# A change to a kernel

A Trainium2 kernel in raw Bass. Each change is traced through the code before it is run; then its result is given, and at the end why.

## The inputs

From the reference program:

~~~python
kernel_name = 'mk_prb_d1_jaxref_r4_b132f3'
~~~

The reference program's inputs, by name, type and shape:

~~~text
L0_attn_x: float32 [4, 2048, 256]
L0_attn_Wq: float32 [256, 1024]
L0_attn_bq: float32 [1024]
L0_attn_Wk: float32 [256, 1024]
L0_attn_bk: float32 [1024]
L0_attn_Wv: float32 [256, 1024]
L0_attn_bv: float32 [1024]
L0_attn_Wo: float32 [1024, 256]
L0_attn_bo: float32 [256]
L0_ffn_Wq: float32 [256, 256]
L0_ffn_routers: float32 [255, 256]
L0_ffn_leaf_keys: float32 [256, 256]
L0_ffn_leaf_values: float32 [256, 256]
L0_ffn_Wout_w: float32 [256, 256]
L0_ffn_Wout_b: float32 [256]
~~~

## The kernel

This version passes the check below.

~~~python
from contextlib import ExitStack
import concourse.bass as bass
from concourse import mybir
ALU = mybir.AluOpType
ACT = mybir.ActivationFunctionType
F32 = mybir.dt.float32
F32R = mybir.dt.float32r
P = 128
HEADS, D = 16, 64
PAIRS = HEADS // 2
TOK = 512
CH = TOK // P
AUG = D + 1
HALF = PAIRS // 2
EPS_ATTN = 1e-6
EPS_NORM = 1e-5
AHEAD = 1
FIRST_FILLS = (["xnT0", "xnT1"] + [f"V0c{c}" for c in range(CH)] + ["K0", "tree_out0", "Q0", "tree_out1",
                                                                  "gate0", "gate1"])
FILLS = []
for _p in range(PAIRS - 1):
    FILLS += [f"K{_p + 1}", f"Q{_p + 1}"]
    if _p < CH:
        FILLS.append(f"V1c{_p}")
    elif _p < CH + 2:
        FILLS.append(f"leafT{_p - CH}")
FILLS += ["xnT0", "xnT1"] + [f"V0c{c}" for c in range(CH)] + ["K0", "y0", "Q0", "y1", "gate0", "gate1"]
PER_BANK = len(FILLS) // 2
FIRST_PER_BANK = len(FIRST_FILLS) // 2
assert len(FILLS) % 2 == 0 and len(FIRST_FILLS) % 2 == 0
def bank_of(name):
    return FILLS.index(name) % 2
def count_of(name, g):
    return g * PER_BANK + (FIRST_PER_BANK + FILLS.index(name) // 2 + 1)
def count_before(name, g):
    return g * PER_BANK + (FIRST_PER_BANK + FILLS.index(name) // 2 + 1 - PER_BANK)
def first_count(name):
    return FIRST_FILLS.index(name) // 2 + 1
def attention_and_tree_layer(nc, x, Wq, bq, Wk, bk, Wv, bv, Wo, bo,
                             tree_Wq, routers, leaf_keys, leaf_values, Wout_w, Wout_b, out):
    batches, seq, hid = x.shape
    KT_ = hid // P
    MACROS = seq // TOK
    inner = HEADS * D
    leaves = leaf_values.shape[0]
    nodes = routers.shape[0]
    depth = leaves.bit_length() - 1
    LT = leaves // P
    assert KT_ == 2 and LT == 2 and nodes == leaves - 1 and Wq.shape[1] == inner
    x_rows = x.rearrange("b (t c p) d -> (b t) p c d", c=CH, p=P)
    out_rows = out.rearrange("b (t c p) d -> (b t) p c d", c=CH, p=P)
    with ExitStack() as ctx:
        def sb(name, shape, dt=F32):
            return ctx.enter_context(nc.sbuf_tensor(name, shape, dt))
        def sem(name):
            return ctx.enter_context(nc.semaphore(name))
        wq = sb("wq", [P, 2, KT_, inner], F32R)
        wk = sb("wk", [P, 2, KT_, inner], F32R)
        wv = sb("wv", [P, 2, KT_, inner], F32R)
        wo = sb("wo", [P, 2, PAIRS, hid], F32R)
        route = sb("route", [P, 2, KT_, leaves], F32R)
        tree_w = sb("tree_w", [P, 2, LT, hid], F32R)
        ident = sb("ident", [P, P])
        bias_rows = sb("bias_rows", [2 * PAIRS, P])
        neg_bias = sb("neg_bias", [P, 2 * PAIRS])
        bias_one = sb("bias_one", [P, 2 * PAIRS])
        bv_all = sb("bv_all", [P, inner])
        y_bias = sb("y_bias", [P, 2, hid])
        minus_half = sb("minus_half", [P, CH])
        x_in = sb("x_in", [P, CH, hid])
        y_buf = sb("y_buf", [P, 2, CH, hid])
        resid, y_tile = y_buf[:, 0], y_buf[:, 1]
        xn = sb("xn", [P, CH, hid])
        stats = sb("stats", [P, CH, 6])
        mean_var = sb("mean_var", [P, CH, 2])
        rstd = sb("rstd", [P, CH])
        xnT = sb("xnT", [P, 2, KT_, TOK], F32R)
        v_aug = sb("v_aug", [P, 2, CH, 2 * HALF * AUG])
        ffn_tok = sb("ffn_tok", [P, CH * leaves * 2 + CH * leaves // 2])
        gate = ffn_tok[:, 0:CH * leaves].rearrange("p (c n) -> p c n", c=CH)
        leaf_even = ffn_tok[:, CH * leaves:2 * CH * leaves].rearrange("p (c n) -> p c n", c=CH)
        leaf_odd = ffn_tok[:, 2 * CH * leaves:].rearrange("p (c n) -> p c n", c=CH)
        leafT = sb("leafT", [P, 2, LT, TOK], F32R)
        oT = sb("oT", [P, 2, PAIRS, TOK], F32R)
        kT = sb("kT", [P, 2, TOK])
        qT = sb("qT", [P, 2, TOK])
        ex = sb("ex", [P, 2, TOK])
        k_tok = sb("k_tok", [P, CH, P])
        k_split = sb("k_split", [P, 2, TOK], F32R)
        aT = sb("aT", [P, CH, 2, P])
        state = sb("state", [P, PAIRS, 2 * AUG])
        snap = sb("snap", [P, CH - 1, 2 * AUG])
        o_tok = sb("o_tok", [P, CH, P])
        den = sb("den", [P, 4])
        rden = sb("rden", [P, 4])
        with nc.sbuf_tensor("stage0", [P, KT_ * inner], F32) as stage0:
            pass
        q_split = sb("q_split", [P, 2, CH, 2, P], F32R)
        stage_of = {"wv": stage0[:, :], "wk": y_buf[:, :, :, :].rearrange("p a c d -> p (a c d)"),
                    "wq": v_aug[:, 1].rearrange("p c n -> p (c n)")[:, 0:KT_ * inner], "wo": stage0[:, :]}
        small = [ffn_tok[:, i * 2 * hid:(i + 1) * 2 * hid].rearrange("p (t n) -> p t n", t=2) for i in range(4)]
        routers_in, tree_wq_in, leaf_in, wout_in = small
        routersT = aT[:, 0:2].rearrange("p c h n -> p (c h n)").rearrange("p (t n) -> p t n", t=2)
        leafvT = aT[:, 2:4].rearrange("p c h n -> p (c h n)").rearrange("p (t n) -> p t n", t=2)
        woutT = k_tok[:, :, :].rearrange("p c n -> p (c n)").rearrange("p (t n) -> p t n", t=2)
        def bank(name):
            return ctx.enter_context(nc.psum_tensor(name, [P, 512], F32))
        work = [bank("work0"), bank("work1")]
        s_bank = [bank("s_first"), bank("s_second")]
        o_bank = [bank("o_first"), bank("o_second")]
        kv_bank = bank("kv_bank")
        tr_bank = bank("tr_bank")
        def w(name):
            return work[bank_of(name)]
        loaded = {n: sem(f"{n}_loaded") for n in ("wv", "wk", "wq", "wo", "small", "bias", "bcast")}
        x_loaded = sem("x_loaded")
        x_consumed = sem("x_consumed")
        ident_ready = sem("ident_ready")
        consts_ready = sem("consts_ready")
        ones_ready = sem("ones_ready")
        split_hi = sem("split_hi")
        split_done = sem("split_done")
        biasT_filled = sem("biasT_filled")
        bias_ready = sem("bias_ready")
        treeT_filled = sem("treeT_filled")
        treeT_ready = sem("treeT_ready")
        route_filled = sem("route_filled")
        route_hi = sem("route_hi")
        route_ready = sem("route_ready")
        pool_step = sem("pool_step")
        stats_step = sem("stats_step")
        moments_ready = sem("moments_ready")
        rstd_ready = sem("rstd_ready")
        xn_ready = sem("xn_ready")
        work_filled = [sem("work0_filled"), sem("work1_filled")]
        work_drained = [sem("work0_drained"), sem("work1_drained")]
        hi_ready = sem("hi_ready")
        relu_ready = sem("relu_ready")
        exp_ready = sem("exp_ready")
        k_hi = sem("k_hi")
        k_split_ready = sem("k_split_ready")
        q_zeroed = sem("q_zeroed")
        q_hi = sem("q_hi")
        q_split_ready = sem("q_split_ready")
        k_tr_filled = sem("k_tr_filled")
        k_tok_ready = sem("k_tok_ready")
        s_filled = sem("s_filled")
        s_copied = sem("s_copied")
        a_masked = sem("a_masked")
        kv_filled = sem("kv_filled")
        snap_step = sem("snap_step")
        snap_ready = sem("snap_ready")
        state_ready = sem("state_ready")
        state_reset = sem("state_reset")
        o_filled = sem("o_filled")
        den_step = sem("den_step")
        o_normed = sem("o_normed")
        o_tr_filled = sem("o_tr_filled")
        oT_hi = sem("oT_hi")
        oT_ready = sem("oT_ready")
        leaf_step = sem("leaf_step")
        leaf_ready = sem("leaf_ready")
        y_stored = sem("y_stored")
        def wait_apart(eng, semaphore, value):
            if isinstance(value, int):
                eng.wait_ge(semaphore, value)
                return
            eng.reg_mov(scratch[eng.engine], value)
            eng.wait_ge(ident_ready, 1)
            eng.wait_ge(semaphore, scratch[eng.engine])
        def passes(lhs, rhs):
            return ((lhs(0), rhs(0)), (lhs(0), rhs(1)), (lhs(1), rhs(0)))
        scratch = {eng.engine: eng.alloc_register("scratch") for eng in (nc.gpsimd, nc.vector, nc.tensor)}
        for eng in (nc.gpsimd, nc.vector, nc.tensor):
            eng.reg_mov(scratch[eng.engine], 0)
        block = ctx.enter_context(nc.Block())
        @block.sync
        def _(sp):
            sp.sem_inc(y_stored, AHEAD)
            sp.dma_start(x_in[:, :, :], x_rows[0]).then_inc(x_loaded, 16)
            for i, b in enumerate((bq, bk)):
                sp.dma_start(bias_rows[i * PAIRS:(i + 1) * PAIRS, :],
                             b.rearrange("(r n) -> r n", n=P)).then_inc(loaded["bias"], 16)
            for name, src in (("wv", Wv), ("wk", Wk), ("wq", Wq)):
                sp.dma_start(stage_of[name].rearrange("p (t n) -> p t n", t=KT_),
                             src.rearrange("(t p) n -> p t n", p=P)).then_inc(loaded[name], 16)
            sp.dma_start(bv_all[:, :], bv.partition_broadcast(P)).then_inc(loaded["bcast"], 16)
            sp.dma_start(y_bias[:, 0], bo.partition_broadcast(P)).then_inc(loaded["bcast"], 16)
            sp.dma_start(y_bias[:, 1], Wout_b.partition_broadcast(P)).then_inc(loaded["bcast"], 16)
            sp.wait_ge(consts_ready, 1)
            sp.dma_start(routers_in[:, 0], routers[0:P, :]).then_inc(loaded["small"], 16)
            sp.dma_start(routers_in[0:nodes - P, 1], routers[P:nodes, :]).then_inc(loaded["small"], 16)
            for dst, src in ((tree_wq_in, tree_Wq), (leaf_in, leaf_values), (wout_in, Wout_w)):
                sp.dma_start(dst, src.rearrange("(t p) n -> p t n", p=P)).then_inc(loaded["small"], 16)
            sp.wait_ge(split_done, 1)
            sp.dma_start(stage_of["wo"].rearrange("p (t n) -> p t n", t=PAIRS),
                         Wo.rearrange("(t p) n -> p t n", p=P)).then_inc(loaded["wo"], 16)
            def store(g):
                for i in range(2):
                    sp.wait_ge(work_drained[bank_of(f"y{i}")], count_of(f"y{i}", g))
                    sp.dma_start(out_rows[bass.ds(g, 1), :, 2 * i:2 * i + 2, :].rearrange("a p c d -> (a p) c d"),
                                 y_tile[:, 2 * i:2 * i + 2, :]).then_inc(y_stored, 16)
            last = batches * MACROS - 1
            with sp.Fori(0, last) as g:
                sp.wait_ge(x_consumed, g + 1)
                sp.dma_start(x_in[:, :, :], x_rows[bass.ds(g + 1, 1)].rearrange("a p c d -> (a p) c d"))\
                  .then_inc(x_loaded, 16)
                store(g)
            sp.wait_ge(x_consumed, last + 1)
            sp.dma_start(x_in[:, :, :], x_rows[0]).then_inc(x_loaded, 16)
            store(last)
            sp.wait_ge(y_stored, AHEAD + 32 * (last + 1))
            sp.wait_ge(x_loaded, 16 * (last + 2))
        @block.gpsimd
        def _(pool):
            pool.memset(routers_in[:, 1], 0.0).then_inc(consts_ready, 1)
            pool.memset(ident[:, :], 0.0).then_inc(pool_step, 1)
            pool.wait_ge(pool_step, 1)
            pool.affine_select(out=ident[:, :], in_=ident[:, :], compare_op=ALU.not_equal, fill=1.0, base=0,
                               pattern=[[-1, P]], channel_multiplier=1).then_inc(ident_ready, 1)
            pool.memset(minus_half[:, :], -0.5).then_inc(pool_step, 1)
            def ones(half):
                heads = v_aug[:, half].rearrange("p c (h e) -> p c h e", e=AUG)
                pool.memset(heads[:, :, :, D:AUG].rearrange("p c h e -> p c (h e)"), 1.0)\
                    .then_inc(ones_ready, 1)
            def inverse_deviation(count):
                wait_apart(pool, moments_ready, count)
                pool.tensor_scalar(rstd[:, :], mean_var[:, :, 1], EPS_NORM, None, ALU.add).then_inc(rstd_ready, 1)
                pool.wait_ge(rstd_ready, 2 * count - 1)
                pool.tensor_tensor(rstd[:, :], rstd[:, :], minus_half[:, :], ALU.pow).then_inc(rstd_ready, 1)
            pool.wait_ge(pool_step, 2)
            inverse_deviation(1)
            ones(0)
            pool.wait_ge(split_done, 3)
            ones(1)
            pool.wait_ge(treeT_ready, 3)
            pool.wait_ge(loaded["bcast"], 48)
            pool.tensor_tensor(y_bias[:, 0], y_bias[:, 0], y_bias[:, 1], ALU.add).then_inc(pool_step, 1)
            pool.wait_ge(pool_step, 3)
            LEVEL_STEPS = 2 * depth + 1
            def level(l, g):
                n = 1 << l
                bufs = (leaf_even, leaf_odd)
                src, dst = bufs[l % 2], bufs[(l + 1) % 2]
                kids = dst[:, :, 0:2 * n].rearrange("p c (n k) -> p c n k", k=2)
                left, right = kids[:, :, :, 0], kids[:, :, :, 1]
                g_l = gate[:, :, n - 1:2 * n - 1]
                wait_apart(pool, leaf_step, g * LEVEL_STEPS + 2 * l + 1)
                if l == 0:
                    pool.tensor_copy(right, g_l).then_inc(leaf_step, 1)
                    pool.tensor_scalar(left, g_l, -1.0, 1.0, ALU.mult, ALU.add).then_inc(leaf_step, 1)
                    return
                pool.tensor_tensor(right, src[:, :, 0:n], g_l, ALU.mult).then_inc(leaf_step, 1)
                pool.wait_ge(leaf_step, g * LEVEL_STEPS + 2 * l + 2)
                last = pool.tensor_tensor(left, src[:, :, 0:n], right, ALU.subtract)
                last.then_inc(leaf_step, 1)
            def unit(p, g):
                for i in range(2):
                    part = aT[:, 2 * i:2 * i + 2].rearrange("p c h n -> p (c h) n")
                    wait_apart(pool, s_copied, g * (2 * PAIRS) + (AHEAD + 2 * p + i + 1))
                    pool.affine_select(out=part, in_=part, compare_op=ALU.is_ge, fill=0.0, base=0,
                                       pattern=[[0, 4], [1, P]], channel_multiplier=-1).then_inc(a_masked, 1)
                if p == 0:
                    pool.wait_ge(work_drained[bank_of("y1")], count_before("y1", g))
                    pool.wait_ge(x_loaded, g * 16 + 16)
                    pool.tensor_tensor(resid, x_in[:, :, :],
                                       y_bias[:, 0].unsqueeze(1).to_broadcast([P, CH, hid]), ALU.add)\
                        .then_inc(x_consumed, 1)
                    for i in range(2):
                        wait_apart(pool, work_drained[bank_of(f"gate{i}")], count_before(f"gate{i}", g))
                    pool.tensor_scalar(gate, gate, 0.5, 0.5, ALU.mult, ALU.add).then_inc(leaf_step, 1)
                if p < CH:
                    for l in range(p * depth // CH, (p + 1) * depth // CH):
                        level(l, g)
                if p == CH:
                    inverse_deviation(g + 2)
            with pool.Fori(0, batches) as b:
                with pool.Fori(0, MACROS) as m:
                    g = pool.snap(b * MACROS + m)
                    for p in range(PAIRS):
                        unit(p, g)
        @block.scalar
        def _(act):
            def split(name, dst, count):
                act.wait_ge(loaded[name], 16)
                act.activation(dst[:, 0].rearrange("p t n -> p (t n)"), stage_of[name], ACT.Copy)\
                   .then_inc(split_hi, 1)
            def hi_of_work(name, count, dst, n_cols=TOK):
                act.wait_ge(work_filled[bank_of(name)], count)
                act.activation(dst, w(name)[:, 0:n_cols], ACT.Copy).then_inc(hi_ready, 1)
            def exponential(name, count, done):
                kind, p = name[0], int(name[1:])
                slot = 0 if kind == "K" else 1
                col = p + (PAIRS if kind == "K" else 0)
                act.wait_ge(work_filled[bank_of(name)], count)
                act.activation(ex[:, slot], w(name)[:, :], ACT.Relu, scale=-1.0, bias=neg_bias[:, col:col + 1])\
                   .then_inc(relu_ready, 1)
                act.wait_ge(relu_ready, done + 1)
                act.activation(ex[:, slot], ex[:, slot], ACT.Exp, scale=-1.0).then_inc(exp_ready, 1)
            def hi_of_k(p, drained):
                act.wait_ge(work_drained[bank_of(f"K{p}")], drained)
                act.activation(k_split[:, 0], kT[:, p % 2], ACT.Copy).then_inc(k_hi, 1)
            def hi_of_q(p, drained):
                act.wait_ge(work_drained[bank_of(f"Q{p}")], drained)
                for h in range(2):
                    rows = slice(h * D, (h + 1) * D)
                    last = act.activation(q_split[rows, 0, :, h], qT[rows, p % 2].rearrange("p (c n) -> p c n", n=P),
                                          ACT.Copy)
                last.then_inc(q_hi, 1)
            def half_gates(i, count):
                act.wait_ge(work_filled[bank_of(f"gate{i}")], count)
                act.activation(gate[:, 2 * i:2 * i + 2, :].rearrange("p c n -> p (c n)"), w(f"gate{i}")[:, :],
                               ACT.Tanh, scale=0.5).then_inc(work_drained[bank_of(f"gate{i}")], 1)
            def copy_oT(p, g):
                act.wait_ge(o_tr_filled, g * PAIRS + (p + 1))
                act.activation(oT[:, 0, p], tr_bank[:, :], ACT.Copy).then_inc(oT_hi, 1)
            act.sem_inc(s_copied, AHEAD)
            split("wv", wv, 1)
            for t in range(KT_):
                hi_of_work(f"xnT{t}", first_count(f"xnT{t}"), xnT[:, 0, t])
            split("wk", wk, 2)
            split("wq", wq, 3)
            act.wait_ge(bias_ready, 2)
            exponential("K0", first_count("K0"), 0)
            hi_of_k(0, first_count("K0"))
            for i, (src, dst) in enumerate(((s_bank[0], routersT), (s_bank[1], leafvT), (o_bank[0], woutT))):
                act.wait_ge(treeT_filled, i + 1)
                act.activation(dst.rearrange("p t n -> p (t n)"), src[:, :], ACT.Copy).then_inc(treeT_ready, 1)
            for i in range(LT):
                act.wait_ge(work_filled[1], first_count(f"tree_out{i}"))
                act.activation(tree_w[:, 0, i], work[1][:, 0:hid], ACT.Copy).then_inc(hi_ready, 1)
                if i == 0:
                    exponential("Q0", first_count("Q0"), 1)
            act.wait_ge(route_filled, 1)
            act.activation(route[:, 0].rearrange("p t n -> p (t n)"), kv_bank[:, :], ACT.Copy).then_inc(route_hi, 1)
            for i in range(2):
                half_gates(i, first_count(f"gate{i}"))
            split("wo", wo, 4)
            act.wait_ge(q_zeroed, 1)
            hi_of_q(0, first_count("Q0"))
            PHI = 2 * PAIRS
            def unit(p, g):
                act.wait_ge(k_tr_filled, g * PAIRS + (p + 1))
                act.activation(k_tok[:, :, :].rearrange("p c n -> p (c n)"), tr_bank[:, :], ACT.Copy)\
                   .then_inc(k_tok_ready, 1)
                if p < PAIRS - 1:
                    exponential(f"K{p + 1}", count_of(f"K{p + 1}", g), g * PHI + (2 + 2 * p))
                else:
                    hi_of_work("xnT0", count_of("xnT0", g), xnT[:, 0, 0])
                if p > 0:
                    copy_oT(p - 1, g)
                for h in range(2):
                    act.wait_ge(s_filled, g * (2 * PAIRS) + (2 * p + h + 1))
                    act.activation(aT[:, 2 * h:2 * h + 2].rearrange("p c h n -> p (c h n)"), s_bank[h][:, :],
                                   ACT.Copy).then_inc(s_copied, 1)
                if p < PAIRS - 1:
                    hi_of_k(p + 1, count_of(f"K{p + 1}", g))
                if p < PAIRS - 1:
                    exponential(f"Q{p + 1}", count_of(f"Q{p + 1}", g), g * PHI + (3 + 2 * p))
                else:
                    hi_of_work("xnT1", count_of("xnT1", g), xnT[:, 0, 1])
                if CH <= p < CH + LT:
                    t = p - CH
                    hi_of_work(f"leafT{t}", count_of(f"leafT{t}", g), leafT[:, 0, t])
                if p < PAIRS - 1:
                    hi_of_q(p + 1, count_of(f"Q{p + 1}", g))
            with act.Fori(0, batches) as b:
                with act.Fori(0, MACROS) as m:
                    g = act.snap(b * MACROS + m)
                    for p in range(PAIRS):
                        unit(p, g)
                    copy_oT(PAIRS - 1, g)
                    exponential("K0", count_of("K0", g), g * PHI + (2 + 2 * (PAIRS - 1)))
                    hi_of_k(0, count_of("K0", g))
                    exponential("Q0", count_of("Q0", g), g * PHI + (3 + 2 * (PAIRS - 1)))
                    hi_of_q(0, count_of("Q0", g))
                    for i in range(2):
                        half_gates(i, count_of(f"gate{i}", g))
        @block.vector
        def _(dve):
            def layer_norm(count):
                dve.wait_ge(x_loaded, count * 16)
                for c in range(CH):
                    dve.bn_stats(stats[:, c], x_in[:, c]).then_inc(stats_step, 1)
                for c in range(CH):
                    wait_apart(dve, stats_step, count * CH + (c + 1 - CH))
                    last = dve.bn_aggr(mean_var[:, c], stats[:, c])
                last.then_inc(moments_ready, 1)
            def normalise(count):
                dve.wait_ge(moments_ready, count)
                dve.wait_ge(rstd_ready, 2 * count)
                for c in range(CH):
                    last = dve.tensor_scalar(xn[:, c], x_in[:, c], mean_var[:, c, 0:1], rstd[:, c:c + 1],
                                             ALU.subtract, ALU.mult)
                last.then_inc(xn_ready, 1)
            def split(name, dst, count):
                dve.wait_ge(split_hi, count)
                dve.tensor_tensor(dst[:, 1].rearrange("p t n -> p (t n)"), stage_of[name],
                                  dst[:, 0].bitcast(F32).rearrange("p t n -> p (t n)"), ALU.subtract)\
                   .then_inc(split_done, 1)
            def lo_of_work(name, dst, hi, done):
                dve.wait_ge(hi_ready, done)
                dve.tensor_tensor(dst, w(name)[:, :], hi.bitcast(F32), ALU.subtract)\
                   .then_inc(work_drained[bank_of(name)], 1)
            def phi(name, done):
                kind, p = name[0], int(name[1:])
                slot, dst = (0, kT) if kind == "K" else (1, qT)
                col = p + (PAIRS if kind == "K" else 0)
                dve.wait_ge(exp_ready, done)
                dve.scalar_tensor_tensor(out=dst[:, p % 2], in0=w(name)[:, :], scalar=bias_one[:, col:col + 1],
                                         in1=ex[:, slot], op0=ALU.add, op1=ALU.max)\
                   .then_inc(work_drained[bank_of(name)], 1)
            def lo_of_k(p, done):
                dve.wait_ge(k_hi, done)
                dve.tensor_tensor(k_split[:, 1], kT[:, p % 2], k_split[:, 0].bitcast(F32), ALU.subtract)\
                   .then_inc(k_split_ready, 1)
            def lo_of_q(p, done):
                dve.wait_ge(q_hi, done)
                for h in range(2):
                    rows = slice(h * D, (h + 1) * D)
                    last = dve.tensor_tensor(q_split[rows, 1, :, h], qT[rows, p % 2].rearrange("p (c n) -> p c n", n=P),
                                             q_split[rows, 0, :, h].bitcast(F32), ALU.subtract)
                last.then_inc(q_split_ready, 1)
            def values(name, count):
                half, c = int(name[1]), int(name[3:])
                n = 2 * HALF * D
                dst = v_aug[:, half, c].rearrange("p (h e) -> p h e", e=AUG)[:, :, 0:D]
                dve.wait_ge(work_filled[bank_of(name)], count)
                dve.tensor_tensor(dst, w(name)[:, :].rearrange("p (h e) -> p h e", e=D),
                                  bv_all[:, half * n:(half + 1) * n].rearrange("p (h e) -> p h e", e=D), ALU.add)\
                   .then_inc(work_drained[bank_of(name)], 1)
            for counter in (state_ready, o_normed, oT_ready):
                dve.sem_inc(counter, AHEAD)
            layer_norm(1)
            normalise(1)
            split("wv", wv, 1)
            dve.wait_ge(biasT_filled, 1)
            dve.tensor_scalar(neg_bias[:, :], tr_bank[:, 0:2 * PAIRS], -1.0, None, ALU.mult).then_inc(bias_ready, 1)
            dve.tensor_scalar(bias_one[:, :], tr_bank[:, 0:2 * PAIRS], 1.0, None, ALU.add).then_inc(bias_ready, 1)
            for t in range(KT_):
                lo_of_work(f"xnT{t}", xnT[:, 1, t], xnT[:, 0, t], t + 1)
            split("wk", wk, 2)
            dve.wait_ge(loaded["bcast"], 48)
            for c in range(2):
                values(f"V0c{c}", first_count(f"V0c{c}"))
            split("wq", wq, 3)
            for c in range(2, CH):
                values(f"V0c{c}", first_count(f"V0c{c}"))
            phi("K0", 1)
            lo_of_k(0, 1)
            for i in range(LT):
                dve.wait_ge(hi_ready, KT_ + i + 1)
                dve.tensor_tensor(tree_w[:, 1, i], work[1][:, 0:hid], tree_w[:, 0, i].bitcast(F32), ALU.subtract)\
                   .then_inc(work_drained[1], 1)
                if i == 0:
                    phi("Q0", 2)
            dve.wait_ge(route_hi, 1)
            dve.tensor_tensor(route[:, 1].rearrange("p t n -> p (t n)"), kv_bank[:, :],
                              route[:, 0].bitcast(F32).rearrange("p t n -> p (t n)"), ALU.subtract)\
               .then_inc(route_ready, 1)
            split("wo", wo, 4)
            dve.wait_ge(split_done, 4)
            dve.memset(q_split[:, :, :, :, :].bitcast(F32), 0.0).then_inc(q_zeroed, 1)
            lo_of_q(0, 1)
            dve.wait_ge(ones_ready, 2)
            HI_FIRST = KT_ + LT
            HI = KT_ + LT
            def add_state(c, before, after, step, sem_, inc):
                off = (c % 2) * 2 * AUG
                for h in range(2):
                    rows, cols = slice(h * D, (h + 1) * D), slice(h * AUG, (h + 1) * AUG)
                    last = dve.tensor_tensor(after[rows, cols], kv_bank[rows, off + h * AUG:off + (h + 1) * AUG],
                                             before[rows, cols], ALU.add)
                last.then_inc(sem_, inc)
            def norm(i, p, g):
                v = o_bank[i][:, 0:4 * AUG].rearrange("p (n e) -> p n e", e=AUG)
                n = 2 * p + i
                dve.wait_ge(o_filled, g * (2 * PAIRS) + (n + 1))
                dve.tensor_scalar(den[:, :], v[:, :, D], EPS_ATTN, None, ALU.add).then_inc(den_step, 1)
                dve.wait_ge(den_step, g * (4 * PAIRS) + (2 * n + 1))
                dve.reciprocal(rden[:, :], den[:, :]).then_inc(den_step, 1)
                dve.wait_ge(den_step, g * (4 * PAIRS) + (2 * n + 2))
                dst = o_tok[:, 2 * i:2 * i + 2].rearrange("p c (h e) -> p (c h) e", e=D)
                dve.tensor_tensor(dst, v[:, :, 0:D], rden[:, :].unsqueeze(2).to_broadcast([P, 4, D]), ALU.mult)\
                   .then_inc(o_normed, 1)
            def lo_of_oT(p, g):
                dve.wait_ge(oT_hi, g * PAIRS + (p + 1))
                dve.tensor_tensor(oT[:, 1, p], tr_bank[:, :], oT[:, 0, p].bitcast(F32), ALU.subtract)\
                   .then_inc(oT_ready, 1)
            PHI = 2 * PAIRS
            def unit(p, g):
                if p < PAIRS - 1:
                    phi(f"K{p + 1}", g * PHI + (2 + 2 * p + 1))
                else:
                    lo_of_work("xnT0", xnT[:, 1, 0], xnT[:, 0, 0], g * HI + (HI_FIRST + LT + 1))
                dve.wait_ge(kv_filled, g * (2 * PAIRS) + (2 * p + 1))
                add_state(0, state[:, p], snap[:, 0], 0, snap_step, 1)
                dve.wait_ge(snap_step, g * PAIRS + (p + 1))
                add_state(1, snap[:, 0], snap[:, 1], 1, snap_ready, 1)
                if p > 0:
                    lo_of_oT(p - 1, g)
                if p < PAIRS - 1:
                    lo_of_k(p + 1, g * PAIRS + (p + 2))
                dve.wait_ge(kv_filled, g * (2 * PAIRS) + (2 * p + 2))
                dve.wait_ge(snap_ready, g * (2 * PAIRS) + (2 * p + 1))
                add_state(2, snap[:, 1], snap[:, 2], 2, snap_ready, 1)
                if p < PAIRS - 1:
                    phi(f"Q{p + 1}", g * PHI + (2 + 2 * p + 2))
                else:
                    lo_of_work("xnT1", xnT[:, 1, 1], xnT[:, 0, 1], g * HI + (HI_FIRST + LT + 2))
                norm(0, p, g)
                dve.wait_ge(snap_ready, g * (2 * PAIRS) + (2 * p + 2))
                add_state(3, snap[:, 2], state[:, p], 3, state_ready, 1)
                if p < CH:
                    values(f"V1c{p}", count_of(f"V1c{p}", g))
                elif p < CH + LT:
                    t = p - CH
                    lo_of_work(f"leafT{t}", leafT[:, 1, t], leafT[:, 0, t], g * HI + (HI_FIRST + t + 1))
                if p < CH:
                    lo_of_q(p + 1, g * PAIRS + (p + 2))
                norm(1, p, g)
                if CH <= p < PAIRS - 1:
                    lo_of_q(p + 1, g * PAIRS + (p + 2))
                if p == CH:
                    layer_norm(g + 2)
                if p == CH + 1:
                    normalise(g + 2)
            with dve.Fori(0, batches) as b:
                dve.wait_ge(state_ready, b * (MACROS * PAIRS) + AHEAD)
                dve.memset(state[:, :, :], 0.0).then_inc(state_reset, 1)
                dve.wait_ge(state_reset, b * 2 + 1)
                dve.memset(snap[:, :, :], 0.0).then_inc(state_reset, 1)
                wait_apart(dve, state_reset, b * 2 + 2)
                with dve.Fori(0, MACROS) as m:
                    g = dve.snap(b * MACROS + m)
                    for p in range(PAIRS):
                        unit(p, g)
                    for c in range(2):
                        values(f"V0c{c}", count_of(f"V0c{c}", g))
                    lo_of_oT(PAIRS - 1, g)
                    for c in range(2, CH):
                        values(f"V0c{c}", count_of(f"V0c{c}", g))
                    dve.wait_ge(y_stored, g * 32 + AHEAD)
                    for i, kind in enumerate("KQ"):
                        phi(f"{kind}0", g * PHI + (2 + 2 * (PAIRS - 1) + i + 1))
                        (lo_of_k if kind == "K" else lo_of_q)(0, g * PAIRS + (PAIRS + 1))
                        name = f"y{i}"
                        dve.wait_ge(work_filled[bank_of(name)], count_of(name, g))
                        dve.tensor_tensor(y_tile[:, 2 * i:2 * i + 2], w(name)[:, :].rearrange("p (c d) -> p c d", d=hid),
                                          resid[:, 2 * i:2 * i + 2], ALU.add)\
                           .then_inc(work_drained[bank_of(name)], 1)
        @block.tensor
        def _(pe):
            def split_product(dst, lhs, rhs, tiles):
                steps = [s for t in range(tiles) for s in passes(lambda a, t=t: lhs(a, t), lambda a, t=t: rhs(a, t))]
                for i, (l, r) in enumerate(steps):
                    last = pe.matmul(dst, l, r, start=i == 0, stop=i == len(steps) - 1)
                return last
            def fill(name):
                dst = w(name) if name in FILLS else work[FIRST_FILLS.index(name) % 2]
                if name[0] in "KQ":
                    wt, p = (wk if name[0] == "K" else wq), int(name[1:])
                    return split_product(dst[:, :], lambda a, t: wt[:, a, t, p * P:(p + 1) * P],
                                         lambda a, t: xnT[:, a, t], KT_)
                if name[0] == "V":
                    half, c, n = int(name[1]), int(name[3:]), 2 * HALF * D
                    return split_product(dst[:, 0:n], lambda a, t: xnT[:, a, t, c * P:(c + 1) * P],
                                         lambda a, t: wv[:, a, t, half * n:(half + 1) * n], KT_)
                if name.startswith("xnT") or name.startswith("leafT"):
                    t, src = int(name[-1]), xn if name[0] == "x" else leaf_even
                    for c in range(CH):
                        last = pe.transpose(dst[:, c * P:(c + 1) * P], src[:, c, t * P:(t + 1) * P], ident[:, :])
                    return last
                if name.startswith("gate"):
                    i = int(name[-1])
                    for j in range(2):
                        c = 2 * i + j
                        last = split_product(dst[:, j * leaves:(j + 1) * leaves],
                                             lambda a, t: xnT[:, a, t, c * P:(c + 1) * P],
                                             lambda a, t: route[:, a, t], KT_)
                    return last
                if name.startswith("tree_out"):
                    i = int(name[-1])
                    for t in range(KT_):
                        last = pe.matmul(dst[:, 0:hid], leafvT[:, t, i * P:(i + 1) * P], woutT[:, t],
                                         start=t == 0, stop=t == KT_ - 1)
                    return last
                i = int(name[-1])
                for j in range(2):
                    c = 2 * i + j
                    cols = slice(c * P, (c + 1) * P)
                    last = split_product(dst[:, j * hid:(j + 1) * hid],
                                         lambda a, t: oT[:, a, t, cols] if t < PAIRS else leafT[:, a, t - PAIRS, cols],
                                         lambda a, t: wo[:, a, t] if t < PAIRS else tree_w[:, a, t - PAIRS],
                                         PAIRS + LT)
                return last
            def first_fill(name):
                i = FIRST_FILLS.index(name)
                if i >= 2:
                    pe.wait_ge(work_drained[i % 2], i // 2)
                fill(name).then_inc(work_filled[i % 2], 1)
            def loop_fill(name, g):
                pe.wait_ge(work_drained[bank_of(name)], g * PER_BANK + (FIRST_PER_BANK + FILLS.index(name) // 2))
                fill(name).then_inc(work_filled[bank_of(name)], 1)
            pe.wait_ge(ident_ready, 1)
            pe.wait_ge(loaded["bias"], 32)
            pe.transpose(tr_bank[:, 0:2 * PAIRS], bias_rows[:, :], ident[0:2 * PAIRS, 0:2 * PAIRS])\
              .then_inc(biasT_filled, 1)
            pe.wait_ge(xn_ready, 1)
            first_fill("xnT0")
            first_fill("xnT1")
            pe.wait_ge(split_done, 1)
            for c in range(CH):
                if c == 0:
                    pe.wait_ge(work_drained[1], 1)
                first_fill(f"V0c{c}")
            pe.wait_ge(split_done, 2)
            first_fill("K0")
            pe.wait_ge(loaded["small"], 80)
            for src, dst in ((routers_in, s_bank[0]), (leaf_in, s_bank[1]), (wout_in, o_bank[0])):
                v = dst[:, :].rearrange("p (t n) -> p t n", t=2)
                for i in range(2):
                    for j in range(2):
                        last = pe.transpose(v[:, i, j * P:(j + 1) * P], src[:, j, i * P:(i + 1) * P], ident[:, :])
                last.then_inc(treeT_filled, 1)
            pe.wait_ge(treeT_ready, 3)
            first_fill("tree_out0")
            pe.wait_ge(split_done, 3)
            first_fill("Q0")
            first_fill("tree_out1")
            for i in range(KT_):
                for t in range(KT_):
                    last = pe.matmul(kv_bank[:, i * leaves:(i + 1) * leaves], tree_wq_in[:, t, i * P:(i + 1) * P],
                                     routersT[:, t], start=t == 0, stop=t == KT_ - 1)
            last.then_inc(route_filled, 1)
            pe.wait_ge(route_ready, 1)
            first_fill("gate0")
            first_fill("gate1")
            pe.wait_ge(split_done, 4)
            def transpose_o(p, g):
                pe.wait_ge(o_normed, g * (2 * PAIRS) + (AHEAD + 2 * p + 2))
                pe.wait_ge(k_tok_ready, g * PAIRS + min(p + 2, PAIRS))
                for c in range(CH):
                    last = pe.transpose(tr_bank[:, c * P:(c + 1) * P], o_tok[:, c], ident[:, :])
                last.then_inc(o_tr_filled, 1)
            def outer_products(i, p, g):
                half, off = p // HALF, (p % HALF) * 2 * AUG
                for c in (2 * i, 2 * i + 1):
                    last = pe.matmul(kv_bank[:, (c % 2) * 2 * AUG:(c % 2 + 1) * 2 * AUG], k_tok[:, c],
                                     v_aug[:, half, c, off:off + 2 * AUG], start=True, stop=True)
                last.then_inc(kv_filled, 1)
            def attend(i, p, g):
                half = p // HALF
                for c in (2 * i, 2 * i + 1):
                    at = (c % 2) * 2 * AUG
                    before = state[:, p] if c == 0 else snap[:, c - 1]
                    pe.matmul(o_bank[i][:, at:at + 2 * AUG], qT[:, p % 2, c * P:(c + 1) * P], before,
                              start=True, stop=False)
                    for h in range(2):
                        off = (2 * (p % HALF) + h) * AUG
                        last = pe.matmul(o_bank[i][:, at + h * AUG:at + (h + 1) * AUG], aT[:, c, h],
                                         v_aug[:, half, c, off:off + AUG], start=False, stop=h == 1)
                last.then_inc(o_filled, 1)
            def unit(p, g):
                if p == 0:
                    pe.wait_ge(work_drained[bank_of("K0")], count_before("K0", g))
                    pe.wait_ge(oT_ready, g * PAIRS + AHEAD)
                elif p == 1:
                    pe.wait_ge(work_drained[bank_of("K1")], count_of("K1", g))
                    pe.wait_ge(k_tok_ready, g * PAIRS + 1)
                else:
                    pe.wait_ge(work_drained[bank_of(f"K{p}")], count_of(f"K{p}", g))
                    pe.wait_ge(oT_ready, g * PAIRS + (AHEAD + p - 1))
                for c in range(CH):
                    last = pe.transpose(tr_bank[:, c * P:(c + 1) * P], kT[:, p % 2, c * P:(c + 1) * P], ident[:, :])
                last.then_inc(k_tr_filled, 1)
                if p < PAIRS - 1:
                    loop_fill(f"K{p + 1}", g)
                else:
                    pe.wait_ge(xn_ready, g + 2)
                    loop_fill("xnT0", g)
                if p > 0:
                    transpose_o(p - 1, g)
                pe.wait_ge(k_split_ready, g * PAIRS + (p + 1))
                pe.wait_ge(q_split_ready, g * PAIRS + (p + 1))
                pe.wait_ge(s_copied, g * (2 * PAIRS) + (AHEAD + 2 * p))
                for c in range(CH):
                    at = (c % 2) * 2 * P
                    last = split_product(s_bank[c // 2][:, at:at + 2 * P],
                                         lambda a, t: k_split[:, a, c * P:(c + 1) * P],
                                         lambda a, t: q_split[:, a, c].rearrange("p h n -> p (h n)"), 1)
                    if c % 2:
                        last.then_inc(s_filled, 1)
                if p == HALF:
                    pe.wait_ge(work_drained[bank_of("V1c3")], count_of("V1c3", g))
                    pe.wait_ge(work_drained[bank_of("V1c2")], count_of("V1c2", g))
                pe.wait_ge(k_tok_ready, g * PAIRS + (p + 1))
                pe.wait_ge(state_ready, g * PAIRS + (AHEAD + p))
                outer_products(0, p, g)
                if p < PAIRS - 1:
                    loop_fill(f"Q{p + 1}", g)
                else:
                    loop_fill("xnT1", g)
                pe.wait_ge(snap_ready, g * (2 * PAIRS) + (2 * p + 1))
                outer_products(1, p, g)
                pe.wait_ge(a_masked, g * (2 * PAIRS) + (2 * p + 2))
                pe.wait_ge(o_normed, g * (2 * PAIRS) + (AHEAD + 2 * p))
                attend(0, p, g)
                if p < CH:
                    loop_fill(f"V1c{p}", g)
                elif p < CH + LT:
                    if p == CH:
                        pe.wait_ge(leaf_step, (g + 1) * (2 * depth + 1))
                    loop_fill(f"leafT{p - CH}", g)
                pe.wait_ge(snap_ready, g * (2 * PAIRS) + (2 * p + 2))
                attend(1, p, g)
            with pe.Fori(0, batches) as b:
                wait_apart(pe, state_reset, b * 2 + 2)
                with pe.Fori(0, MACROS) as m:
                    g = pe.snap(b * MACROS + m)
                    for p in range(PAIRS):
                        unit(p, g)
                    for t in range(KT_):
                        pe.wait_ge(work_drained[bank_of(f"xnT{t}")], count_of(f"xnT{t}", g))
                    for c in range(2):
                        loop_fill(f"V0c{c}", g)
                    transpose_o(PAIRS - 1, g)
                    for name in ("V0c2", "V0c3", "K0"):
                        loop_fill(name, g)
                    pe.wait_ge(oT_ready, g * PAIRS + (AHEAD + PAIRS))
                    for name in ("y0", "Q0", "y1", "gate0", "gate1"):
                        loop_fill(name, g)
_INS = ['L0_attn_x', 'L0_attn_Wq', 'L0_attn_bq', 'L0_attn_Wk', 'L0_attn_bk', 'L0_attn_Wv', 'L0_attn_bv',
        'L0_attn_Wo', 'L0_attn_bo', 'L0_ffn_Wq', 'L0_ffn_routers', 'L0_ffn_leaf_keys', 'L0_ffn_leaf_values',
        'L0_ffn_Wout_w', 'L0_ffn_Wout_b']
def kernel(**inputs):
    import numpy as _np
    import concourse.bacc as _bacc
    from concourse import mybir as _mybir
    from concourse.bass_utils import run_bass_kernel_spmd as _run
    nc = _bacc.Bacc("TRN2", target_bir_lowering=False, num_devices=1)
    arrays, args = {}, []
    for name in _INS:
        a = _np.ascontiguousarray(inputs[name])
        arrays[f"in_{name}_dram"] = a
        args.append(nc.dram_tensor(f"in_{name}_dram", a.shape, _mybir.dt.from_np(a.dtype), kind="ExternalInput").ap())
    shape = inputs['L0_attn_x'].shape
    out = nc.dram_tensor("out_dram", shape, _mybir.dt.float32, kind="ExternalOutput").ap()
    attention_and_tree_layer(nc, *args, out)
    r = _run(nc, [arrays], core_ids=[0])
    return r.results[0]["out_dram"]
~~~

## The check

Each version is built for the chip and then run in the instruction-level simulator with its race detector on. The run must end, and the outputs must be finite and agree with the reference within bounds. A version can fail by a data race, a semaphore race, a deadlock, NaN or inf, wrong values, a read of memory that it has not written, or a refusal by the build. The simulator fills memory that was never written with NaN and refuses most reads of bytes that still belong to an earlier tile.

## Change 1, to the kernel above

~~~diff
--- before.py
+++ after.py
@@ -142,6 +142,7 @@
         q_zeroed = sem("q_zeroed")
         q_hi = sem("q_hi")
         q_split_ready = sem("q_split_ready")
+        q_low_ready = sem("q_low_ready")
         k_tr_filled = sem("k_tr_filled")
         k_tok_ready = sem("k_tok_ready")
         s_filled = sem("s_filled")
@@ -170,6 +171,11 @@
             eng.wait_ge(semaphore, scratch[eng.engine])
         def passes(lhs, rhs):
             return ((lhs(0), rhs(0)), (lhs(0), rhs(1)), (lhs(1), rhs(0)))
+        SHARED = range(CH + 1, PAIRS)
+        def lo_of_queries(eng, p, h):
+            rows = slice(h * D, (h + 1) * D)
+            return eng.tensor_tensor(q_split[rows, 1, :, h], qT[rows, p % 2].rearrange("p (c n) -> p c n", n=P),
+                                     q_split[rows, 0, :, h].bitcast(F32), ALU.subtract)
         scratch = {eng.engine: eng.alloc_register("scratch") for eng in (nc.gpsimd, nc.vector, nc.tensor)}
         for eng in (nc.gpsimd, nc.vector, nc.tensor):
             eng.reg_mov(scratch[eng.engine], 0)
@@ -272,6 +278,9 @@
                 if p < CH:
                     for l in range(p * depth // CH, (p + 1) * depth // CH):
                         level(l, g)
+                if p + 1 in SHARED:
+                    pool.wait_ge(q_hi, g * PAIRS + (p + 2))
+                    lo_of_queries(pool, p + 1, 0).then_inc(q_low_ready, 1)
                 if p == CH:
                     inverse_deviation(g + 2)
             with pool.Fori(0, batches) as b:
@@ -416,10 +425,9 @@
                    .then_inc(k_split_ready, 1)
             def lo_of_q(p, done):
                 dve.wait_ge(q_hi, done)
-                for h in range(2):
-                    rows = slice(h * D, (h + 1) * D)
-                    last = dve.tensor_tensor(q_split[rows, 1, :, h], qT[rows, p % 2].rearrange("p (c n) -> p c n", n=P),
-                                             q_split[rows, 0, :, h].bitcast(F32), ALU.subtract)
+                last = lo_of_queries(dve, p, 1)
+                if p not in SHARED:
+                    last = lo_of_queries(dve, p, 0)
                 last.then_inc(q_split_ready, 1)
             def values(name, count):
                 half, c = int(name[1]), int(name[3:])
@@ -683,6 +691,8 @@
                     transpose_o(p - 1, g)
                 pe.wait_ge(k_split_ready, g * PAIRS + (p + 1))
                 pe.wait_ge(q_split_ready, g * PAIRS + (p + 1))
+                if p in SHARED:
+                    pe.wait_ge(q_low_ready, g * len(SHARED) + (SHARED.index(p) + 1))
                 pe.wait_ge(s_copied, g * (2 * PAIRS) + (AHEAD + 2 * p))
                 for c in range(CH):
                     at = (c % 2) * 2 * P
~~~

### Trace

1. The diff, hunk by hunk.
 - `q_low_ready = sem("q_low_ready")`: one new semaphore.
 - `SHARED = range(CH + 1, PAIRS)` is pairs 5, 6, 7. `lo_of_queries(eng, p, h)` does the subtract on rows 0:64 or 64:128 of `q_split[.., 1, :, h]` from `qT[.., p % 2]` and `q_split[.., 0, :, h]`.
 - Pool `unit`: after the levels and before `inverse_deviation`, it waits `q_hi`, does half 0 of pair p+1 and increments `q_low_ready`.
 - DVE `lo_of_q`: half 1 first, then half 0 only when the pair is not shared.
 - PE `unit`: one more wait, on `q_low_ready`, before the score matmuls.

2. Which pairs get each half. The Pool acts when `p + 1 in SHARED`, so at p = 4, 5, 6, for pairs 5, 6, 7. DVE calls `lo_of_q(p+1)` at p = 0..3 for pairs 1..4, at p = 4..6 for pairs 5..7, and for pair 0 in the prologue and at the macro's tail. Pairs 0..4 take both halves on DVE; pairs 5..7 take half 1 there and half 0 on the Pool. Every low half is written exactly once per pair. The off-diagonal blocks, such as rows 0:64 with h = 1, keep their zeros from the DVE memset.

3. Semaphore numbers. `q_hi` gets 1 in the prologue from `hi_of_q(0)`, then one per unit 0..6, then one at the tail: 8 per g. In g = 0, unit 4's `hi_of_q(5)` is the sixth increment, and the Pool's wait is 0 + 4 + 2 = 6. In unit 6 it is the eighth, and the wait is 8. For g = 1, the tail of g = 0 made 9, units 0..4 make 14, and the wait is 8 + 6 = 14. On `q_low_ready` the Pool adds 3 per g; PE waits g*3 + 1, 2, 3 for pairs 5, 6, 7 through `SHARED.index(p)` = 0, 1, 2. Only the Pool increments it, once per instruction in queue order, and nothing clears it. The wait expressions are of the same form as `g * LEVEL_STEPS + ...`, with 2*8+1 = 17, so a multiplier of 3 adds no new kind of operand.

4. Are the Pool's inputs complete at its first read? `qT[rows, p % 2]` for pair 5 is written by DVE's `phi("Q5")`, which increments `work_drained`. ACT's `hi_of_q` waits that count before its copies, and its last copy increments `q_hi`. The increment sits on the h = 1 copy, while the Pool reads the h = 0 output. The Trainium skill gives ACT as a strict FIFO, so the h = 0 copy precedes it; DVE also reads the h = 0 output after this same semaphore for unshared pairs. Both inputs are therefore written before the Pool reads.

5. Can the Pool's write of pair 5's low half meet PE still reading pair 4's? ACT in unit 4 passes `act.wait_ge(s_filled, ...)` for h = 0 and 1 before reaching `hi_of_q(5)`. `s_filled` is on the score matmuls, whose second count follows c = 3. With g = 0 and p = 4 the counts are 9 and 10. So the Pool's wait on `q_hi` at 6 comes after all pair 4 scores have completed. The same chain holds in units 5 and 6 with counts to 12 and 14. No overlap remains.

6. Who may overwrite what the Pool reads? Formerly DVE did both the read and the next `phi`, in one queue; now the read is elsewhere. `qT` slot 1 holds pair 5 and is next written by `phi("Q7")` in unit 6. That needs `exp_ready`, from ACT after `work_filled` of Q7, which PE fills in unit 6, well after unit 5's `pe.wait_ge(q_low_ready, g*3 + 1)`. Pair 6 in slot 0 is next overwritten by Q0 at the tail, filled after PE's unit 6 wait. Pair 7 in slot 1 is next overwritten by Q1 of g + 1, after PE's unit 7 wait. For the high part, ACT's `hi_of_q(6)` overwrites `q_split[0:64, 0, :, 0]`: it needs Q6 drained, and Q6 is filled in unit 5 after the same PE wait. After pair 7, `hi_of_q(0)` needs the tail's Q0 fill, again later than PE's wait for pair 7. Each overwrite is ordered through PE.

7. Does a later DVE low write meet the Pool's? Pair 0's half 0 on DVE follows `q_hi` of the tail, which follows PE's unit 7 scores and so the Pool's pair 7 write. Pair 5's Pool write follows pair 4's DVE write, because PE waited `q_split_ready` for pair 4 before the scores that ACT observed through `s_filled`. While the Pool handles rows 0:64 with h = 0, DVE handles rows 64:128 with h = 1: disjoint partitions. The reordered DVE pair still puts `q_split_ready` on its last instruction.

8. Could the new Pool wait stall the machine? In unit 4 the Pool has already issued both masks (`a_masked` 9 and 10) and finished levels 0..3's units. It waits for `q_hi` = 6. ACT first does `exponential("Q5")`, then `hi_of_work("leafT0")`, then `hi_of_q(5)`. leafT0 needs PE past `attend(0, 4)`, which needs `a_masked` 10, and `leaf_step` 17, produced in Pool units 0..3. All precede the new wait. Q5's fill precedes them on PE. Unit 5 has the same shape with leafT1.

9. Next, `inverse_deviation(g + 2)` now follows the new operation. It needs DVE's `layer_norm(g + 2)`, after DVE's unit 4 `lo_of_q(5)`, which does not wait for the Pool. DVE's `normalise` at the end of unit 5 needs the resulting `rstd`; PE's unit 5 needs `q_low_ready` 1, incremented before the Pool enters `inverse_deviation`. No cycle. In unit 6 there is only `hi_of_q(7)` to await. The counts repeat for later g.

10. Legality. The Pool operands are all SBUF, with matching start partition 0, 64 partitions and free shape [4, 128]. PSUM is untouched. Subtract on the Pool already occurs in `level`, with F32 output. The new output is F32R, as DVE's was; the Trainium skill does not say whether GpSimd writes that type differently, which leaves a small doubt. The instruction's neighbours use `aT`, `mean_var` and `rstd`, which are other buffers, so the skill's warning that successive Pool instructions do not synchronise the cores finds no dependent pair here.

11. Weighing. The riskiest new access is the Pool's read of `qT`, no longer in DVE's queue before the next `phi`; PE's `pe.wait_ge(q_low_ready, ...)` closes it, standing before the fill that the next `phi` needs. No race, miscount or cycle was found, and the arithmetic is the same per half. The forecast is a pass, with F32R output on the Pool as the remaining doubt.

Verdict before the run: it passes the check (chance of passing: 88 in 100).

### Result

The version passed the check.

## Why change 1 passed

A near version failed with a data race:

~~~text
RaceCondition: Serialization hazard (Pool instruction with Q7 core 0 reading SBUF partitions 64-79 then Pool instruction with Q7 core 4 reading SBUF partitions 64-79): the earlier instruction is Pool instruction #43 and engine Pool is only synchronized with Pool instructions through #42 when the current instruction issues; two Q7 cores both reading, or both writing, the same 16 SBUF partitions at the same time can corrupt data and hang the Pool engine (seen on trn2 hardware). Make the Pool engine wait for the earlier instruction's completion before it issues the current one.
Earlier instruction:
[cut]
~~~

From that version to this one:

~~~diff
--- before.py
+++ after.py
@@ -281,5 +281,5 @@
                 if p + 1 in SHARED:
                     pool.wait_ge(q_hi, g * PAIRS + (p + 2))
-                    lo_of_queries(pool, p + 1, 1).then_inc(q_low_ready, 1)
+                    lo_of_queries(pool, p + 1, 0).then_inc(q_low_ready, 1)
                 if p == CH:
                     inverse_deviation(g + 2)
@@ -426,7 +426,7 @@
             def lo_of_q(p, done):
                 dve.wait_ge(q_hi, done)
-                last = lo_of_queries(dve, p, 0)
+                last = lo_of_queries(dve, p, 1)
                 if p not in SHARED:
-                    last = lo_of_queries(dve, p, 1)
+                    last = lo_of_queries(dve, p, 0)
                 last.then_inc(q_split_ready, 1)
             def values(name, count):
~~~

The most fragile place is which half of the query split goes to the Pool. This version issues `lo_of_queries(pool, p + 1, 0)`, and the helper's `rows = slice(h * D, (h + 1) * D)` gives partitions 0 to 63. The Q7 cores are counted from the operand's start partition, so cores 0 to 3 take 16 partitions each, as in every other Pool compute instruction here, all of which start at partition 0.

The near version passed 1 in that line, giving rows 64:128. Core 0 then reads partitions 64-79, which belong to core 4 in any full-height instruction. The message names exactly that: core 0 reading 64-79, "then Pool instruction with Q7 core 4 reading SBUF partitions 64-79". The pair is likely the shared subtract and the next full-height one, `inverse_deviation`'s first `tensor_scalar` in unit 4; the message is cut before naming it. The waits between them, in `wait_apart`, are on `ident_ready`, raised once in the prologue, and on DVE's `moments_ready`, and neither waits for the subtract's completion. Sharing a buffer is not required.

The rule comes from the message: two cores both reading, or both writing, the same 16 partitions at once. The data ordering, through `q_hi` and `q_low_ready`, is equal in both versions.

The trace in hindsight. The forecast was right. Steps 3 to 7 soundly close the counts and overwrites: for g = 0 the Pool waits for `q_hi` at 6, 7, 8, and PE's `q_low_ready` waits are 1, 2, 3. Step 10 held the deciding fact, "matching start partition 0", but used it only for operand legality. It closed the neighbour check with "finds no dependent pair here", a test the near version would also pass; the hazard needs no dependent pair, only different cores both reading, or both writing, the same 16 partitions with no wait or explicit drain for the earlier instruction between them, so the real risk was not closed. No statement is false. The result settles the F32R doubt for the build and simulator; the F32R write on a chip is not run.

To carry over. When a partial-height operation moves to the Pool, check its start partition against those of its Pool neighbours: without a wait for its completion, a different start can put two Q7 cores on the same 16 partitions even in unrelated buffers.
